# A change to a kernel

A Trainium2 kernel in raw Bass. Each change is traced through the code before it is run; then its result is given, and at the end why.

## The inputs

From the reference program:

~~~python
kernel_name = 'mk_lm_tower_d1_tok_ids512_r4_45e92a'
~~~

The reference program's inputs, by name, type and shape:

~~~text
x: int32 [32, 128]
L0_tok_W: float32 [128, 50257]
L0_tok_b: float32 [128]
L0_attn_W_qkv: float32 [128, 384]
L0_attn_b_qkv: float32 [384]
L0_attn_W_out: float32 [128, 128]
L0_attn_b_out: float32 [128]
L0_attn_decay_logits: float32 [8]
L0_attn_ln_g: float32 [128]
L0_attn_ln_b: float32 [128]
L0_ffn_Wgate: float32 [128, 32]
L0_ffn_bgate: float32 [32]
L0_ffn_Wg: float32 [32, 128, 256]
L0_ffn_bg: float32 [32, 256]
L0_ffn_Wu: float32 [32, 128, 256]
L0_ffn_bu: float32 [32, 256]
L0_ffn_Wd: float32 [32, 256, 128]
L0_ffn_bd: float32 [32, 128]
~~~

## The kernel

This version passes the check below. Parts that the changes do not touch are left out, as marked.

~~~python
from contextlib import ExitStack
import concourse.bass as bass
from concourse import mybir
F32 = mybir.dt.float32
BF16 = mybir.dt.bfloat16
I32 = mybir.dt.int32
U32 = mybir.dt.uint32
ALU = mybir.AluOpType
ACT = mybir.ActivationFunctionType
AXX = mybir.AxisListType.X
NOT_EQUAL = ALU.not_equal
P = 128
SEQS = 32
D = 128
HEADS = 8
HD = D // HEADS
E = 32
FF = 256
TOP = 2
TOK = SEQS * P
U = 2
UNITS = SEQS // U
W = U * P
REG = TOK + P
TILES = TOP * TOK // P + E
ROW = D + 2
# ... lines 27 to 29 left out
DEN_EPS = 1e-6
# ... lines 31 to 34 left out
BIAS_N = 2 * FF + D
def build(nc, ids, wt, rows, bqk, decay, wqkv, wout, wgate, wgu, wd, ebias, out):
    ctx = ExitStack()
    with ctx:
        def sb(name, shape, dt=F32):
            return ctx.enter_context(nc.sbuf_tensor(name, shape, dt))
# ... lines 41 to 45 left out
        y_dram = nc.dram_tensor("expert_rows", [TOP * TOK, D], F32, kind="Internal").ap()
        wgu_sb = sb("wgu_sb", [P, E * 2 * FF])
        wd_sb = sb("wd_sb", [P, E * 2 * D])
        wqkv_sb = sb("wqkv_sb", [P, 3 * D])
        wout_sb = sb("wout_sb", [P, D])
        wgate_sb = sb("wgate_sb", [P, E])
# ... lines 52 to 60 left out
        ident = sb("ident", [P, P])
        tri = sb("tri", [P, P], BF16)
        ones_bf = sb("ones_bf", [P, P], BF16)
# ... lines 64 to 66 left out
        iota_e = sb("iota_e", [P, E])
        eoff = sb("eoff", [P, E])
        tokid = sb("tokid", [P, TOP, SEQS], I32)
        pad_rows = sb("pad_rows", [P, PADS, ROW])
        bias_bf = sb("bias_bf", [P, BIAS_N + 2 * D], BF16)
# ... lines 72 to 77 left out
        nm1 = sb("nm1", [P, U])
        nm2 = sb("nm2", [P, U])
        nm3 = sb("nm3", [P, U])
        st1 = sb("st1", [P, U, 6])
        mv1 = sb("mv1", [P, U, 2])
# ... lines 83 to 89 stand in the diff
        kd = sb("kd", [P, 2, W])
        qeo = sb("qeo", [P, 2, U, 2, P])
        qd = sb("qd", [P, W])
        vx = sb("vx", [P, 2, U, HEADS, HD + 1])
        sm = sb("sm", [P, 4, U * 2, P])
        eb3 = sm[:, 0:2, :, :].rearrange("p b c d -> p (b c d)")[:, 0:BIAS_N + 2 * D]
        ebm = sm[:, 2:4, :, :].rearrange("p b c d -> p (b c d)")[:, 0:(BIAS_N + 2 * D) // 2].bitcast(BF16)
        den = sb("den", [P, U * HEADS])
        rec = sb("rec", [P, U * HEADS])
        o = sb("o", [P, U, D])
        oT = sb("oT", [P, W])
        aon = sb("aon", [P, U, D])
        hlb = sb("hlb", [P, U, D])
        st2 = sb("st2", [P, U, 6])
        mv2 = sb("mv2", [P, U, 2])
        ln2 = sb("ln2", [P, U])
        rs2 = sb("rs2", [P, U])
# ... lines 107 to 111 left out
        rr = sb("rr", [P, 2, TOP, U, ROW])
        x2T = sb("x2T", [P, W])
        lg = sb("lg", [P, U, E])
        mx = sb("mx", [P, U, 8])
        mi = sb("mi", [P, U, 8], U32)
        mif = sb("mif", [P, U, TOP])
        ls = sb("ls", [P, U, E + TOP])
        es = sb("es", [P, U, E + TOP])
        ssum = sb("ssum", [P, U])
        rsum = sb("rsum", [P, U])
        mk = sb("mk", [P, TOP, U, E])
        msum = sb("msum", [P, U, E], BF16)
        cum = sb("cum", [P, 2, E], BF16)
        mpair = sb("mpair", [P, E], BF16)
        rank = sb("rank", [P, U, E])
        slotp = sb("slotp", [P, TOP, U, E])
        slotf = sb("slotf", [P, TOP, U])
        slot = sb("slot", [P, 2, TOP, U], U32)
# ... lines 130 to 150 left out
        tab_e = sb("tab_e", [1, TILES], I32)
        tab_b = sb("tab_b", [1, TILES], I32)
        R = 8
# ... lines 154 to 163 left out
        bank = [ps(f"bank{i}", [P, 512]) for i in range(8)]
        sc_ps = bank[0:4]
        xnT_ps = bank[4][:, 0:W]
        v_ps = bank[4][:, W:2 * W]
        qk_ps = bank[5]
        nd_ps = bank[6][:, 0:U * HEADS * (HD + 1)].rearrange("p (a f) -> p a f", f=HD + 1)
        oT_ps = bank[6][:, 0:W]
        ao_ps = bank[6][:, W:2 * W]
        x2T_ps = bank[7][:, 0:W]
        lg_ps = bank[7][:, W:W + U * E]
        rk_ps = bank[7][:, W + U * E:W + 2 * U * E]
# ... lines 175 to 193 left out
        h_ready = sem("h_ready")
        nm1_ready = sem("nm1_ready")
        nm2_ready = sem("nm2_ready")
# ... lines 197 to 200 left out
        den_ready = sem("den_ready")
        o_ready = sem("o_ready")
        oT_made = sem("oT_made")
        aon_ready = sem("aon_ready")
        st1_ready = sem("st1_ready")
        mv1_ready = sem("mv1_ready")
        ln1_ready = sem("ln1_ready")
        rs1_ready = sem("rs1_ready")
        xn_ready = sem("xn_ready")
        xnT_made = sem("xnT_made")
        xnT_ready = sem("xnT_ready")
        qk_made = sem("qk_made")
        v_made = sem("v_made")
        act_qk = sem("act_qk")
        qk_ready = sem("qk_ready")
        v_ready = sem("v_ready")
        sc_made = sem("sc_made")
        sm_ready = sem("sm_ready")
        nd_made = sem("nd_made")
        rec_ready = sem("rec_ready")
        oT_ready = sem("oT_ready")
        ao_made = sem("ao_made")
        st2_ready = sem("st2_ready")
        mv2_ready = sem("mv2_ready")
        ln2_ready = sem("ln2_ready")
        rs2_ready = sem("rs2_ready")
# ... lines 227 to 232 left out
        rr0_ready = sem("rr0_ready")
        rr1_ready = [sem(f"rr1_ready{b}") for b in range(2)]
        x2T_made = sem("x2T_made")
        x2T_ready = sem("x2T_ready")
        lg_made = sem("lg_made")
        lg_ready = sem("lg_ready")
        mx_ready = sem("mx_ready")
        mi_ready = sem("mi_ready")
        mif_ready = sem("mif_ready")
# ... lines 242 to 246 left out
        mk_ready = sem("mk_ready")
        msum_ready = sem("msum_ready")
        mpair_ready = sem("mpair_ready")
        cum_ready = sem("cum_ready")
        rk_made = sem("rk_made")
        rank_ready = sem("rank_ready")
# ... lines 253 to 255 left out
        rows_out = [[sem(f"rows_out{b}{c}") for c in range(TOP * U)] for b in range(2)]
# ... lines 257 to 284 left out
        def stands_first(eng, passed):
            eng.wait_ge(passed, 1)
        def steps(eng, step, first, last):
            n = (last - first) // 2
            if n > 1:
                with eng.Fori(0, n) as t:
                    for k in range(2):
                        step(t * 2 + (first + k), (first + k) % 2)
            else:
                n = 0
# ... lines 295 to 308 stand in the diff
            sp.dma_start(rows_sb[:], rows.rearrange("(a n) -> a n", a=1).broadcast_to([P, ROWS_N])).then_inc(small_in, 16)
            sp.dma_start(bqk_sb[:], bqk).then_inc(small_in, 16)
            sp.dma_start(dl_sb[:], decay).then_inc(small_in, 16)
            sp.dma_start(wqkv_sb[:], wqkv).then_inc(small_in, 16)
            sp.dma_start(wout_sb[:], wout).then_inc(small_in, 16)
            sp.dma_start(wgate_sb[:], wgate).then_inc(small_in, 16)
# ... lines 315 to 322 left out
            for b in range(2):
                for c in range(TOP * U):
                    sp.wait_ge(rows_out[b][c], 16 * (UNITS // 2))
            sp.wait_ge(tab_ready, 2)
            sp.wait_ge(pads_out, 16 * 7)
            def load_tile(j, r, lap):
                row = sp.value_load(tab_b[0:1, bass.ds(j, 1)], min_val=0, max_val=DUMMY)
# ... lines 330 to 332 left out
                sp.dma_start(xs[:, r, :], xs_dram[bass.ds(row, P), :]).then_inc(xs_in[r], 16)
            for r in range(R):
                load_tile(r, r, None)
            with sp.Fori(1, TILES // R) as t:
                for r in range(R):
                    load_tile(t * R + r, r, t * R + (r + 1 - R))
            for r in range(R):
                sp.wait_ge(y_out[r], 16 * (TILES // R))
            y_t = y_dram.rearrange("(k t p) d -> p k t d", k=TOP, p=P)
            sp.wait_ge(gu_made, TILES)
# ... lines 343 to 347 left out
        def _(pool):
            n = [0]
            def made(ins):
                n[0] += 1
                ins.then_inc(pool_const, 1)
# ... lines 353 to 380 left out
            def gather(u, b, staged, count):
                pool.tensor_copy(ids_now[:, b, :], ids_sb[:, bass.ds(u * U, U)]).then_inc(staged, 1)
# ... lines 383 to 388 left out
            def add_b(b, arrived):
                for s in range(U):
                    pool.wait_ge(emb_in[b][s], 16 * arrived)
                pool.tensor_tensor(emb[:, b, :, :], emb[:, b, :, :],
                                   rows_sb[:, None, ROW_TOKB:ROW_TOKB + D].broadcast_to([P, U, D]), ALU.add).then_inc(emb_sum, 1)
            def add_lnb(i, b):
                pool.wait_ge(h_ready, i)
                if not isinstance(i, int) or i >= 2:
                    pool.wait_ge(h2_ready, i - 1)
                pool.tensor_tensor(hlb[:], h[:, b, :, :],
                                   rows_sb[:, None, ROW_LNB:ROW_LNB + D].broadcast_to([P, U, D]), ALU.add).then_inc(hlb_ready, 1)
            def scatter(b, count):
# ... lines 401 to 403 left out
                pool.wait_ge(rr1_ready[b], count)
                for k in range(TOP):
                    for s in range(U):
                        pool.indirect_dma_start(xs_dram, bass.IndirectOffsetOnAxis(ap=slot[:, b, k, s:s + 1], axis=0),
                                                rr[:, b, k, s, :], None).then_inc(rows_out[b][k * U + s], 16)
# ... lines 409 to 413 left out
            def step(i):
                if i + 1 < UNITS:
                    add_b((i + 1) % 2, (i + 1) // 2 + 1)
                if 1 <= i <= UNITS:
                    add_lnb(i, (i - 1) % 2)
                if i + 2 < UNITS:
                    pool.wait_ge(h_ready, i + 1)
                    gather_static(i + 2)
                if i >= 3:
                    scatter((i - 3) % 2, (i - 3) // 2 + 1)
# ... lines 424 to 427 left out
            for i in range(5):
                step(i)
            with pool.Fori(2, UNITS // 2 - 2) as t:
                for b in (1, 0):
# ... lines 432 to 434 left out
                    pool.wait_ge(h_ready, i + 1)
                    gather(i + 2, b, ids_staged[b], t)
                    scatter(1 - b, t)
            for i in range(UNITS - 3, UNITS + 3):
                step(i)
            pool.wait_ge(padidx_ready, 1)
            for k in range(4):
                pool.indirect_dma_start(xs_dram, bass.IndirectOffsetOnAxis(ap=padidx[:, k:k + 1], axis=0),
# ... lines 443 to 445 left out
            for k in range(2):
                pool.indirect_dma_start(xs_dram.rearrange("(n a) d -> n (a d)", a=PADS),
                                        bass.IndirectOffsetOnAxis(ap=padbidx[:, k:k + 1], axis=0),
                                        pad_rows[:].rearrange("p a d -> p (a d)"), None).then_inc(pads_out, 16)
            with pool.Fori(1, TILES // R + 1) as t:
                for r in range(R):
                    stands_first(pool, pool_const)
                    pool.wait_ge(y_ready[r], t)
                    pool.indirect_dma_start(y_dram, bass.IndirectOffsetOnAxis(ap=widx[:, r, 1:2].bitcast(U32), axis=0),
                                            ysb[:, r, :], None, bounds_check=TOP * TOK - 1, oob_is_err=False)\
                        .then_inc(y_out[r], 16)
        @block.scalar
        def _(act):
# ... lines 459 to 462 left out
            def rstd(var, ln, rs, mv_ready, ln_ready, rs_ready, u):
                act.wait_ge(mv_ready, u + 1)
                nc.scalar.activation(ln[:], var[:, :, 1], ACT.Ln, bias=eps_ln[:, 0:1]).then_inc(ln_ready, 1)
                act.wait_ge(ln_ready, u + 1)
                nc.scalar.activation(rs[:], ln[:], ACT.Exp, scale=-0.5).then_inc(rs_ready, 1)
            def make_h(u, b):
                act.wait_ge(emb_sum, u + 1)
                if later(u, 2):
                    act.wait_ge(hlb_ready, u - 1)
# ... lines 472 to 483 stand in the diff
                        for q in range(TOP * U):
                            if b == 0:
                                act.wait_ge(rows_out[b][q], 8 * i - 16)
                            else:
                                act.wait_ge(rows_out[b][q], 8 * i - 24)
                    for s in range(U):
                        ins = nc.scalar.activation(rr[:, b, 0, s, 0:D],
# ... lines 491 to 516 stand in the diff
                    for q in range(2):
                        nc.scalar.activation(relu_qk[:, q, :], qk_ps[:, q * W:(q + 1) * W], ACT.Relu,
# ... lines 519 to 534 stand in the diff
                if first:
                    act.wait_ge(qd_ready, i + 1)
                    if later(i, 2):
                        act.wait_ge(sc_made, 4 * i - 4)
                    for q in range(2):
# ... lines 540 to 545 stand in the diff
                    if later(i, 2):
                        act.wait_ge(aog_ready, i - 1)
                    for s in range(U):
# ... lines 549 to 555 stand in the diff
                act.wait_ge(xT_made, j + 1)
                if not isinstance(j, int) or j >= R:
                    act.wait_ge(gu_made, j - (R - 1))
                nc.scalar.activation(xT[:, r % R, :], xT_ps[r % 2], ACT.Copy).then_inc(xT_ready, 1)
            def silu(j, r):
                act.wait_ge(gu_made, j + 1)
                if not isinstance(j, int) or j >= 2:
# ... lines 563 to 565 left out
            with act.Fori(0, TILES // R - 1) as t:
                for r in range(R):
                    evac_xT_j = t * R + (r + 1)
                    act.wait_ge(xT_made, evac_xT_j + 1)
                    nc.scalar.activation(xT[:, (r + 1) % R, :], xT_ps[(r + 1) % 2], ACT.Copy).then_inc(xT_ready, 1)
                    act.wait_ge(gu_made, t * R + (r + 1))
                    nc.scalar.activation(sg[:, r % 2, :], gu_ps[r % 2][:, 0:FF], ACT.Silu).then_inc(sg_ready, 1)
            for j in range(TILES - R, TILES):
                if j + 1 < TILES:
# ... lines 575 to 581 left out
        def _(dve):
            V = nc.vector
            n = [0]
            def link(ins):
                n[0] += 1
                ins.then_inc(dve_const, 1)
                dve.wait_ge(dve_const, n[0])
            V.memset(eps_ln[:], LN_EPS)
            V.memset(vx[:], 1.0)
# ... lines 591 to 593 left out
            link(V.memset(bias_bf[:], 0.0))
            dve.wait_ge(act_const, 1)
            link(V.tensor_scalar_add(lam[:, 0:1], lam[:, 0:1], 1.0))
            link(V.reciprocal(lam[:, 1:2], lam[:, 0:1]))
            link(V.tensor_scalar(lam[:, 0:1], lam[:, 1:2], 0.01, 0.99, ALU.mult, ALU.add))
            for c in range(7):
                m = 1 << c
                link(V.tensor_scalar(decq[:, m:2 * m], decq[:, 0:m], lam[:, c % 2:c % 2 + 1], None, ALU.mult))
                link(V.tensor_tensor(lam[:, (c + 1) % 2:(c + 1) % 2 + 1], lam[:, c % 2:c % 2 + 1],
                                     lam[:, c % 2:c % 2 + 1], ALU.mult))
            link(V.reciprocal(deck[:], decq[:]))
# ... lines 605 to 607 left out
            link(V.tensor_scalar(par[:, 0:1], par[:, 1:2], -1.0, 1.0, ALU.mult, ALU.add))
            link(V.tensor_scalar_mul(decq[:], decq[:], 1.0 / float(HD) ** 0.5))
# ... lines 610 to 612 left out
            V.tensor_copy(bias_bf[0:32, :], ebm[0:32, :])
            link(V.tensor_tensor(eb3[q, :], eb3[q, :], ebm[q, :], ALU.subtract))
            link(V.tensor_copy(ebm[q, :], eb3[q, :]))
            V.tensor_copy(bias_bf[32:64, :], ebm[32:64, :])
            link(V.tensor_tensor(eb3[q, :], eb3[q, :], ebm[q, :], ALU.subtract))
            link(V.tensor_copy(bias_bf[64:96, :], eb3[64:96, :]))
            V.tensor_copy(sel[:], selp[:, :, None].broadcast_to([P, E, P])).then_inc(bias_ready, 1)
# ... lines 620 to 623 left out
            link(V.tensor_scalar(padsel[:], iota_e[:], pad_e[:, 0:1], None, ALU.is_equal))
            link(V.tensor_scalar(padq[:], padq[:], pad_q[:, 0:1], None, ALU.add))
            lng = rows_sb[:, None, ROW_LNG:ROW_LNG + D].broadcast_to([P, U, D])
            bgate = rows_sb[:, None, ROW_BGATE:ROW_BGATE + E].broadcast_to([P, U, E])
            def stats(src, st, mv, st_ready, mv_ready, u):
                for s in range(U):
                    ins = V.bn_stats(st[:, s, :], src(s))
                ins.then_inc(st_ready, 1)
                stands_first(dve, bias_ready)
                dve.wait_ge(st_ready, u)
                for s in range(U):
                    ins = V.bn_aggr(mv[:, s, :], st[:, s, :])
                ins.then_inc(mv_ready, 1)
            def later(i, k):
                return not isinstance(i, int) or i >= k
            def negmean(nm, mv, rs, rs_ready, nm_ready, u):
# ... lines 640 to 664 stand in the diff
                    V.tensor_tensor(lg[:], lg_ps.rearrange("p (s e) -> p s e", e=E), bgate, ALU.add).then_inc(lg_ready, 1)
                    stands_first(dve, bias_ready)
                    dve.wait_ge(lg_ready, i - 1)
                    for s in range(U):
                        V.max(mx[:, s, :], lg[:, s, :]).then_inc(mx_ready, 1)
                    dve.wait_ge(mx_ready, 2 * i - 2)
                    m1 = mx[:, :, 0:1]
                    V.tensor_tensor(ls[:, :, 0:E], lg[:], m1.broadcast_to([P, U, E]), ALU.subtract).then_inc(ls_ready, 1)
                    V.tensor_tensor(ls[:, :, E:E + TOP], mx[:, :, 0:TOP], m1.broadcast_to([P, U, TOP]),
# ... lines 674 to 704 stand in the diff
                    V.tensor_tensor(qd[:].rearrange("p (s l) -> p s l", l=P),
                                    qk[:, 0, :].rearrange("p (s l) -> p s l", l=P),
                                    decq[:, None, :].broadcast_to([P, U, P]), ALU.mult).then_inc(qd_ready, 1)
# ... lines 708 to 716 stand in the diff
                    dve.wait_ge(rr0_ready, i - 1)
# ... lines 718 to 740 stand in the diff
                if third:
                    dve.wait_ge(slotf_ready, i - 1)
                    V.tensor_copy(slot[:, b, :, :], slotf[:]).then_inc(slot_ready[b], 1)
                if second:
                    dve.wait_ge(aog_ready, i)
                    dve.wait_ge(hlb_ready, i)
                    V.tensor_tensor(h2[:, bass.ds(i * U - U, U), :], aog[:], hlb[:], ALU.add).then_inc(h2_ready, 1)
            def mask(g, u):
                dve.wait_ge(sc_made, u * 4 + (g + 1))
                if later(u, 1):
                    dve.wait_ge(nd_made, u)
                V.tensor_tensor(sm[:, g, :, :], sc_ps[g][:].rearrange("p (a l) -> p a l", l=P),
                                causal[:, None, :].broadcast_to([P, 2 * U, P]), ALU.mult).then_inc(sm_ready, 1)
            skewed(dve, step)
            k = [0]
            def tstep(ins):
                k[0] += 1
                ins.then_inc(tab_step, 1)
# ... lines 759 to 761 left out
            tstep(V.tensor_tensor(padrow_f[:], cnt[:], eoff[:], ALU.add))
            tstep(V.tensor_tensor(padrow_f[:], padrow_f[:], padsel[:], ALU.mult))
            tstep(V.tensor_reduce(padbase[:], padrow_f[:], AXX, ALU.add))
            V.tensor_scalar(padidx[:], padq[:], padbase[:, 0:1], None, ALU.add).then_inc(padidx_ready, 1)
# ... lines 766 to 769 left out
            V.tensor_scalar(padbidx[:], padq[:, 0:2], padblk[:, 0:1], None, ALU.add).then_inc(padidx_ready, 1)
# ... lines 771 to 774 left out
            tstep(V.tensor_tensor_scan(endt[:], onesf[:], ntf[:], 0.0, ALU.mult, ALU.add))
            tstep(V.tensor_scalar(passed[:], endt[:], tileno[:, 0:1], None, ALU.is_le))
            tstep(V.tensor_tensor(passn[:], passed[:], ntf[:], ALU.mult))
            tstep(V.tensor_reduce(tab[:, 0:1], passed[:], AXX, ALU.add))
            tstep(V.tensor_reduce(tab[:, 1:2], passn[:], AXX, ALU.add))
# ... lines 780 to 782 left out
            tstep(V.tensor_tensor(tab[:, 1:2], tab[:, 1:2], tab[:, 2:3], ALU.add))
# ... lines 784 to 787 left out
            V.tensor_copy(tab_e[:], tab_ps[0:1, 0:TILES]).then_inc(tab_ready, 1)
            V.tensor_copy(tab_b[:], tab_ps[0:1, P:P + TILES]).then_inc(tab_ready, 1)
# ... lines 790 to 795 left out
            def gate(t, r):
                j = t * R + r
                dve.wait_ge(sg_ready, j + 1)
                if later(j, 2):
                    dve.wait_ge(hT_made, j - 1)
                V.tensor_tensor(hh[:, r % 2, :], gu_ps[r % 2][:, FF:2 * FF], sg[:, r % 2, :], ALU.mult).then_inc(hh_ready, 1)
            def evac_hT(t, r):
                j = t * R + r
                dve.wait_ge(hT_made, j + 1)
                if later(j, 2):
                    dve.wait_ge(y_made, j - 1)
                V.tensor_copy(hT[:, r % 2, :], hT_ps[r % 2]).then_inc(hT_ready, 1)
            def evac_y(t, r):
                j = t * R + r
                dve.wait_ge(y_made, j + 1)
                V.tensor_scalar(ysb[:, r % R, :], y_ps[r % 2], widx[:, r % R, 0:1], None, ALU.mult).then_inc(y_ready[r % R], 1)
            def estep(t, r, full):
                if full or r + 1 < TILES:
                    copy_widx(t, r + 1)
                if full or r < TILES:
                    gate(t, r)
                if full or 0 <= r - 1 < TILES:
                    evac_hT(t, r - 1)
                if full or 0 <= r - 2 < TILES:
                    evac_y(t, r - 2)
            copy_widx(0, 0)
            for j in range(R):
                estep(0, j, False)
            with dve.Fori(1, TILES // R - 1) as t:
                for r in range(R):
                    estep(t, r, True)
            for j in range(TILES - R, TILES + 2):
                estep(0, j, False)
            for c in range(SEQS // CB):
# ... lines 830 to 832 left out
                V.tensor_tensor(ya[:, q, :], ya[:, q, :], h2[:, q, :], ALU.add).then_inc(sum1_ready, 1)
                dve.wait_ge(sum1_ready, c + 1)
                V.tensor_tensor(yb[:, q, :], ya[:, q, :], yb[:, q, :], ALU.add).then_inc(sum_ready, 1)
        @block.tensor
        def _(pe):
            M = nc.tensor.matmul
            def later(i, k):
                return not isinstance(i, int) or i >= k
# ... lines 841 to 860 stand in the diff
                        pe.wait_ge(rank_ready, i - 2)
# ... lines 862 to 891 stand in the diff
                        pe.wait_ge(aon_ready, i - 1)
                    for g in range(4):
                        pe.wait_ge(sm_ready, 4 * i + (g - 3))
                        for s in range(U):
                            for q in range(2):
# ... lines 897 to 912 stand in the diff
                    if later(i, 3):
                        pe.wait_ge(cum_ready, i - 2)
# ... lines 915 to 920 stand in the diff
            M(cnt_ps, ones_bf[:], cum[:, (UNITS + 1) % 2, :], start=True, stop=True).then_inc(cnt_made, 1)
            pe.wait_ge(tab_step, TAB_STEPS)
            for q in range(2):
                ins = M(tab_ps[0:1, q * P:(q + 1) * P], tab[:, q:q + 1], ident[:], start=True, stop=True)
            ins.then_inc(tab_made, 1)
            pe.wait_ge(tab_ready, 2)
            pe.wait_ge(experts_in, 16 * 12)
            def trans_x(t, r):
                j = t * R + r
                pe.wait_ge(xs_in[r % R], lap(t, r) * 16)
# ... lines 931 to 939 stand in the diff
                M(gu_ps[r % 2][:], xT[:, r % R, :], wgu_sb[:, bass.ds(e * (2 * FF), 2 * FF)], start=True, stop=False)
                M(gu_ps[r % 2][:], sel[:, bass.ds(e, 1), :].rearrange("p a t -> p (a t)"), bias_bf[:, 0:2 * FF],
                  start=False, stop=True).then_inc(gu_made, 1)
            def trans_h(t, r):
                j = t * R + r
                pe.wait_ge(hh_ready, j + 1)
                if later(j, 2):
                    pe.wait_ge(hT_ready, j - 1)
# ... lines 948 to 956 stand in the diff
                for q in range(2):
                    M(y_ps[r % 2], hT[:, r % 2, q * P:(q + 1) * P], wd_sb[:, bass.ds(e * (2 * D) + q * D, D)],
# ... lines 959 to 981 stand in the diff
    from concourse.bass_utils import run_bass_kernel_spmd
    a = {k: np.ascontiguousarray(v) for k, v in inputs.items()}
    b_qkv = a["L0_attn_b_qkv"]
    attn_bias = np.zeros((E, 2 * D), np.float32)
    attn_bias[0, :D] = b_qkv[2 * D:]
    attn_bias[0, D:] = a["L0_attn_b_out"]
    arrays = {
# ... lines 989 to 993 left out
        "decay": np.ascontiguousarray(np.broadcast_to(a["L0_attn_decay_logits"][:, None], (HEADS, HD)).reshape(D, 1)),
# ... lines 995 to 1008 left out
~~~

## The check

Each version is built for the chip and then run in the instruction-level simulator with its race detector on. The run must end, and the outputs must be finite and agree with the reference within bounds. A version can fail by a data race, a semaphore race, a deadlock, NaN or inf, wrong values, a read of memory that it has not written, or a refusal by the build. The simulator fills memory that was never written with NaN and refuses most reads of bytes that still belong to an earlier tile.

## Change 1, to the kernel above

~~~diff
--- before.py
+++ after.py
@@ -83,7 +83,7 @@
         ln1 = sb("ln1", [P, U])
         rs1 = sb("rs1", [P, U])
         xn = sb("xn", [P, U, D])
-        xnT = sb("xnT", [P, W])
+        xnT = sb("xnT", [P, 2, W])
         relu_qk = sb("relu_qk", [P, 2, W])
         exp_qk = sb("exp_qk", [P, 2, W])
         qk = sb("qk", [P, 2, W])
@@ -295,14 +295,15 @@
             for i in range(first + 2 * n, last):
                 step(i, i % 2)
         def skewed(eng, step):
-            step(0, 0, True, False, False)
-            step(1, 1, True, True, False)
-            step(2, 0, True, True, True)
-            step(3, 1, True, True, True)
-            steps(eng, lambda i, b: step(i, b, True, True, True), 4, UNITS - 1)
-            step(UNITS - 1, (UNITS - 1) % 2, True, True, True)
-            step(UNITS, UNITS % 2, False, True, True)
-            step(UNITS + 1, (UNITS + 1) % 2, False, False, True)
+            step(-1, 1, True, False, False, False)
+            step(0, 0, True, True, False, False)
+            step(1, 1, True, True, True, False)
+            step(2, 0, True, True, True, True)
+            step(3, 1, True, True, True, True)
+            steps(eng, lambda i, b: step(i, b, True, True, True, True), 4, UNITS - 1)
+            step(UNITS - 1, (UNITS - 1) % 2, False, True, True, True)
+            step(UNITS, UNITS % 2, False, False, True, True)
+            step(UNITS + 1, (UNITS + 1) % 2, False, False, False, True)
         @block.sync
         def _(sp):
             sp.dma_start(ids_sb[:], ids).then_inc(ids_in, 16)
@@ -472,12 +473,12 @@
                 nc.scalar.activation(h[:, b, :, :], emb[:, b, :, :], ACT.Copy, scale=EMB_SCALE).then_inc(h_ready, 1)
             def later(i, k):
                 return not isinstance(i, int) or i >= k
-            def step(i, b, first, second, third):
+            def step(i, b, norm, first, second, third):
                 c = 1 - b
                 if third:
                     rstd(mv3, ln3, rs3, mv3_ready, ln3_ready, rs3_ready, i - 2)
-                if first:
-                    rstd(mv1, ln1, rs1, mv1_ready, ln1_ready, rs1_ready, i)
+                if norm:
+                    make_h(i + 1, c)
                 if third:
                     act.wait_ge(nm3_ready, i - 1)
                     if later(i, 4):
@@ -491,26 +492,18 @@
                                                    h2[:, bass.ds(i * U + (s - 2 * U), 1), :].rearrange("p a d -> p (a d)"),
                                                    ACT.Identity, bias=nm3[:, s:s + 1], scale=rs3[:, s:s + 1])
                     ins.then_inc(rr0_ready, 1)
-                if first:
-                    act.wait_ge(nm1_ready, i + 1)
-                    if later(i, 1):
-                        act.wait_ge(xnT_made, i)
-                    for s in range(U):
-                        ins = nc.scalar.activation(xn[:, s, :], h[:, b, s, :], ACT.Identity, bias=nm1[:, s:s + 1],
+                    act.wait_ge(x2T_made, i - 1)
+                    nc.scalar.activation(x2T[:], x2T_ps, ACT.Copy).then_inc(x2T_ready, 1)
+                if norm:
+                    rstd(mv1, ln1, rs1, mv1_ready, ln1_ready, rs1_ready, i + 1)
+                    act.wait_ge(nm1_ready, i + 2)
+                    if later(i, 0):
+                        act.wait_ge(xnT_made, i + 1)
+                    for s in range(U):
+                        ins = nc.scalar.activation(xn[:, s, :], h[:, c, s, :], ACT.Identity, bias=nm1[:, s:s + 1],
                                                    scale=rs1[:, s:s + 1])
                     ins.then_inc(xn_ready, 1)
-                if third:
-                    act.wait_ge(x2T_made, i - 1)
-                    nc.scalar.activation(x2T[:], x2T_ps, ACT.Copy).then_inc(x2T_ready, 1)
                 if first:
-                    act.wait_ge(xnT_made, i + 1)
-                    nc.scalar.activation(xnT[:], xnT_ps, ACT.Copy).then_inc(xnT_ready, 1)
-                if third:
-                    act.wait_ge(rr0_ready, i - 1)
-                    nc.scalar.activation(rr[:, b, 1, :, 0:D], rr[:, b, 0, :, 0:D], ACT.Copy).then_inc(rr1_ready[b], 1)
-                if first:
-                    if not (isinstance(i, int) and i == UNITS - 1):
-                        make_h(i + 1, c)
                     act.wait_ge(qk_made, i + 1)
                     if later(i, 1):
                         act.wait_ge(qk_ready, i)
@@ -519,16 +512,14 @@
                                              bias=bqk_sb[:, q:q + 1]).then_inc(act_qk, 1)
                         nc.scalar.activation(exp_qk[:, q, :], qk_ps[:, q * W:(q + 1) * W], ACT.Exp,
                                              bias=bqk_sb[:, q:q + 1]).then_inc(act_qk, 1)
-                    act.wait_ge(v_made, i + 1)
-                    if later(i, 2):
-                        act.wait_ge(nd_made, i - 1)
-                    for s in range(U):
-                        ins = nc.scalar.activation(vx[:, b, s, :, 0:HD],
-                                                   v_ps[:, s * D:(s + 1) * D].rearrange("p (a f) -> p a f", f=HD), ACT.Copy)
-                    ins.then_inc(v_ready, 1)
                 if third:
                     act.wait_ge(ls_ready, 2 * i - 2)
                     nc.scalar.activation(es[:], ls[:], ACT.Exp).then_inc(es_ready, 1)
+                    act.wait_ge(rr0_ready, i - 1)
+                    nc.scalar.activation(rr[:, b, 1, :, 0:D], rr[:, b, 0, :, 0:D], ACT.Copy).then_inc(rr1_ready[b], 1)
+                if norm:
+                    act.wait_ge(xnT_made, i + 2)
+                    nc.scalar.activation(xnT[:, c, :], xnT_ps, ACT.Copy).then_inc(xnT_ready, 1)
                 if second:
                     act.wait_ge(oT_made, i)
                     nc.scalar.activation(oT[:], oT_ps, ACT.Copy).then_inc(oT_ready, 1)
@@ -540,6 +531,13 @@
                         ins = nc.scalar.activation(qeo[:, b, :, q, :], qd[:].rearrange("p (s l) -> p s l", l=P), ACT.Copy,
                                                    scale=par[:, q:q + 1])
                     ins.then_inc(qeo_ready, 1)
+                    act.wait_ge(v_made, i + 1)
+                    if later(i, 2):
+                        act.wait_ge(nd_made, i - 1)
+                    for s in range(U):
+                        ins = nc.scalar.activation(vx[:, b, s, :, 0:HD],
+                                                   v_ps[:, s * D:(s + 1) * D].rearrange("p (a f) -> p a f", f=HD), ACT.Copy)
+                    ins.then_inc(v_ready, 1)
                 if second:
                     rstd(mv2, ln2, rs2, mv2_ready, ln2_ready, rs2_ready, i - 1)
                     act.wait_ge(nm2_ready, i)
@@ -549,7 +547,6 @@
                         ins = nc.scalar.activation(aon[:, s, :], ao_ps[:, s * D:(s + 1) * D], ACT.Identity,
                                                    bias=nm2[:, s:s + 1], scale=rs2[:, s:s + 1])
                     ins.then_inc(aon_ready, 1)
-            make_h(0, 0)
             skewed(act, step)
             nc.scalar.preload_act_table(ACT.Silu)
             def evac_xT(j, r):
@@ -640,25 +637,26 @@
                 dve.wait_ge(rs_ready, u)
                 V.scalar_tensor_tensor(out=nm[:], in0=mv[:, :, 0], scalar=-1.0, in1=rs[:], op0=ALU.mult,
                                        op1=ALU.mult).then_inc(nm_ready, 1)
-            def step(i, b, first, second, third):
+            def step(i, b, norm, first, second, third):
                 c = 1 - b
                 if third:
                     dve.wait_ge(h2_ready, i - 1)
                     stats(lambda s: h2[:, bass.ds(i * U + (s - 2 * U), 1), :].rearrange("p a d -> p (a d)"),
                           st3, mv3, st3_ready, mv3_ready, i - 1)
-                if first:
-                    dve.wait_ge(h_ready, i + 1)
-                    stats(lambda s: h[:, b, s, :], st1, mv1, st1_ready, mv1_ready, i + 1)
                 if second:
                     mask(0, i - 1)
                 if third:
                     negmean(nm3, mv3, rs3, rs3_ready, nm3_ready, i - 1)
                 if second:
                     mask(1, i - 1)
-                if first:
-                    negmean(nm1, mv1, rs1, rs1_ready, nm1_ready, i + 1)
+                if norm:
+                    dve.wait_ge(h_ready, i + 2)
+                    stats(lambda s: h[:, c, s, :], st1, mv1, st1_ready, mv1_ready, i + 2)
                 if second:
                     mask(2, i - 1)
+                if norm:
+                    negmean(nm1, mv1, rs1, rs1_ready, nm1_ready, i + 2)
+                if second:
                     mask(3, i - 1)
                 if third:
                     dve.wait_ge(lg_made, i - 1)
@@ -674,31 +672,14 @@
                                     ALU.subtract).then_inc(ls_ready, 1)
                     for s in range(U):
                         V.max_index(mi[:, s, :], mx[:, s, :], lg[:, s, :]).then_inc(mi_ready, 1)
-                if second:
-                    dve.wait_ge(nd_made, i)
-                    V.tensor_scalar_add(den[:], nd_ps[:, :, HD], DEN_EPS).then_inc(den_ready, 1)
-                if third:
-                    dve.wait_ge(mi_ready, 2 * i - 2)
-                    V.tensor_copy(mif[:], mi[:, :, 0:TOP]).then_inc(mif_ready, 1)
-                if second:
-                    dve.wait_ge(den_ready, i)
-                    V.reciprocal(rec[:], den[:]).then_inc(rec_ready, 1)
-                if third:
-                    dve.wait_ge(mif_ready, i - 1)
-                    for k in range(TOP):
-                        V.tensor_tensor(mk[:, k, :, :], iota_e[:, None, :].broadcast_to([P, U, E]),
-                                        mif[:, :, k:k + 1].broadcast_to([P, U, E]), ALU.is_equal).then_inc(mk_ready, 1)
-                if second:
-                    dve.wait_ge(rec_ready, i)
-                    V.tensor_tensor(o[:].rearrange("p s (a f) -> p (s a) f", f=HD), nd_ps[:, :, 0:HD],
-                                    rec[:, :, None].broadcast_to([P, U * HEADS, HD]), ALU.mult).then_inc(o_ready, 1)
-                if third:
-                    dve.wait_ge(mk_ready, 2 * i - 2)
-                    V.tensor_tensor(msum[:], mk[:, 0, :, :], mk[:, 1, :, :], ALU.add).then_inc(msum_ready, 1)
                 if first:
                     dve.wait_ge(act_qk, 4 * i + 4)
                     V.scalar_tensor_tensor(out=qk[:], in0=exp_qk[:], scalar=1.0, in1=relu_qk[:],
                                            op0=ALU.min, op1=ALU.add).then_inc(qk_ready, 1)
+                if third:
+                    dve.wait_ge(mi_ready, 2 * i - 2)
+                    V.tensor_copy(mif[:], mi[:, :, 0:TOP]).then_inc(mif_ready, 1)
+                if first:
                     dve.wait_ge(qk_ready, i + 1)
                     if later(i, 1):
                         dve.wait_ge(qeo_ready, i)
@@ -708,9 +689,21 @@
                     V.tensor_tensor(kd[:, b, :].rearrange("p (s l) -> p s l", l=P),
                                     qk[:, 1, :].rearrange("p (s l) -> p s l", l=P),
                                     deck[:, None, :].broadcast_to([P, U, P]), ALU.mult).then_inc(kd_ready, 1)
-                if second:
-                    dve.wait_ge(ao_made, i)
-                    stats(lambda s: ao_ps[:, s * D:(s + 1) * D], st2, mv2, st2_ready, mv2_ready, i)
+                if third:
+                    dve.wait_ge(mif_ready, i - 1)
+                    for k in range(TOP):
+                        V.tensor_tensor(mk[:, k, :, :], iota_e[:, None, :].broadcast_to([P, U, E]),
+                                        mif[:, :, k:k + 1].broadcast_to([P, U, E]), ALU.is_equal).then_inc(mk_ready, 1)
+                    dve.wait_ge(mk_ready, 2 * i - 2)
+                    V.tensor_tensor(msum[:], mk[:, 0, :, :], mk[:, 1, :, :], ALU.add).then_inc(msum_ready, 1)
+                if second:
+                    dve.wait_ge(nd_made, i)
+                    V.tensor_scalar_add(den[:], nd_ps[:, :, HD], DEN_EPS).then_inc(den_ready, 1)
+                    dve.wait_ge(den_ready, i)
+                    V.reciprocal(rec[:], den[:]).then_inc(rec_ready, 1)
+                    dve.wait_ge(rec_ready, i)
+                    V.tensor_tensor(o[:].rearrange("p s (a f) -> p (s a) f", f=HD), nd_ps[:, :, 0:HD],
+                                    rec[:, :, None].broadcast_to([P, U * HEADS, HD]), ALU.mult).then_inc(o_ready, 1)
                 if third:
                     dve.wait_ge(es_ready, i - 1)
                     V.tensor_reduce(ssum[:], es[:, :, 0:E], AXX, ALU.add).then_inc(ssum_ready, 1)
@@ -718,23 +711,26 @@
                     V.tensor_copy(rr[:, b, :, :, D + 1].bitcast(I32), tokid[:, :, bass.ds(i * U - 2 * U, U)])
                     dve.wait_ge(ssum_ready, i - 1)
                     V.reciprocal(rsum[:], ssum[:]).then_inc(rsum_ready, 1)
-                if second:
-                    negmean(nm2, mv2, rs2, rs2_ready, nm2_ready, i)
-                if third:
+                    dve.wait_ge(rk_made, i - 1)
+                    V.tensor_tensor(rank[:], rk_ps.rearrange("p (s e) -> p s e", e=E),
+                                    eoff[:, None, :].broadcast_to([P, U, E]), ALU.add).then_inc(rank_ready, 1)
                     dve.wait_ge(rsum_ready, i - 1)
                     V.tensor_tensor(rr[:, b, :, :, D].rearrange("p k s -> p s k"), es[:, :, E:E + TOP],
                                     rsum[:, :, None].broadcast_to([P, U, TOP]), ALU.mult).then_inc(w_ready[b], 1)
-                    dve.wait_ge(rk_made, i - 1)
-                    V.tensor_tensor(rank[:], rk_ps.rearrange("p (s e) -> p s e", e=E),
-                                    eoff[:, None, :].broadcast_to([P, U, E]), ALU.add).then_inc(rank_ready, 1)
                     V.tensor_tensor(mpair[:], msum[:, 0, :], msum[:, 1, :], ALU.add).then_inc(mpair_ready, 1)
                     dve.wait_ge(rank_ready, i - 1)
                     for k in range(TOP):
                         V.tensor_tensor(slotp[:, k, :, :], rank[:], mk[:, k, :, :], ALU.mult).then_inc(slotp_ready, 1)
                     dve.wait_ge(mpair_ready, i - 1)
                     V.tensor_tensor(cum[:, b, :], cum[:, c, :], mpair[:], ALU.add).then_inc(cum_ready, 1)
+                if second:
+                    dve.wait_ge(ao_made, i)
+                    stats(lambda s: ao_ps[:, s * D:(s + 1) * D], st2, mv2, st2_ready, mv2_ready, i)
+                if third:
                     dve.wait_ge(slotp_ready, 2 * i - 2)
                     V.tensor_reduce(slotf[:], slotp[:], AXX, ALU.add).then_inc(slotf_ready, 1)
+                if second:
+                    negmean(nm2, mv2, rs2, rs2_ready, nm2_ready, i)
                 if second:
                     dve.wait_ge(aon_ready, i)
                     V.tensor_tensor(aog[:], aon[:], lng, ALU.mult).then_inc(aog_ready, 1)
@@ -841,20 +837,19 @@
             pe.wait_ge(small_in, 16 * 6)
             pe.wait_ge(pool_const, CONST_POOL)
             pe.wait_ge(bias_ready, 1)
-            def step(i, b, first, second, third):
+            def step(i, b, norm, first, second, third):
                 c = 1 - b
                 if second:
                     pe.wait_ge(kd_ready, i)
                     pe.wait_ge(qeo_ready, i)
                     if later(i, 2):
                         pe.wait_ge(sm_ready, 4 * i - 4)
-                    for s in range(U):
-                        for g in range(4):
+                    for g in range(4):
+                        for s in range(U):
                             rows_g = slice(32 * g, 32 * g + 32)
                             ins = M(sc_ps[g][:, s * 2 * P:(s + 1) * 2 * P], kd[rows_g, c, s * P:(s + 1) * P],
                                     qeo[rows_g, c, s, :, :].rearrange("p q l -> p (q l)"), start=True, stop=True)
-                            if s == U - 1:
-                                ins.then_inc(sc_made, 1)
+                        ins.then_inc(sc_made, 1)
                 if third:
                     pe.wait_ge(rr0_ready, i - 1)
                     if later(i, 3):
@@ -862,30 +857,17 @@
                     for s in range(U):
                         ins = nc.tensor.transpose(x2T_ps[:, s * P:(s + 1) * P], rr[:, b, 0, s, 0:D], ident[:])
                     ins.then_inc(x2T_made, 1)
-                if first:
-                    pe.wait_ge(xn_ready, i + 1)
-                    if later(i, 1):
-                        pe.wait_ge(v_ready, i)
-                    for s in range(U):
-                        ins = nc.tensor.transpose(xnT_ps[:, s * P:(s + 1) * P], xn[:, s, :], ident[:])
-                    ins.then_inc(xnT_made, 1)
-                if third:
-                    pe.wait_ge(x2T_ready, i - 1)
-                    for s in range(U):
-                        ins = M(lg_ps[:, s * E:(s + 1) * E], x2T[:, s * P:(s + 1) * P], wgate_sb[:], start=True, stop=True)
-                    ins.then_inc(lg_made, 1)
                 if first:
                     pe.wait_ge(xnT_ready, i + 1)
                     if later(i, 1):
                         pe.wait_ge(act_qk, 4 * i)
-                    M(qk_ps[:, 0:W], wqkv_sb[:, 0:D], xnT[:], start=True, stop=True)
-                    M(qk_ps[:, W:2 * W], wqkv_sb[:, D:2 * D], xnT[:], start=True, stop=True).then_inc(qk_made, 1)
-                    for s in range(U):
-                        M(v_ps[:, s * D:(s + 1) * D], xnT[:, s * P:(s + 1) * P], wqkv_sb[:, 2 * D:3 * D],
-                          start=True, stop=False)
-                        ins = M(v_ps[:, s * D:(s + 1) * D], ones_bf[0:96, :], bias_bf[0:96, BIAS_N:BIAS_N + D],
-                                start=False, stop=True)
-                    ins.then_inc(v_made, 1)
+                    M(qk_ps[:, 0:W], wqkv_sb[:, 0:D], xnT[:, b, :], start=True, stop=True)
+                    M(qk_ps[:, W:2 * W], wqkv_sb[:, D:2 * D], xnT[:, b, :], start=True, stop=True).then_inc(qk_made, 1)
+                if third:
+                    pe.wait_ge(x2T_ready, i - 1)
+                    for s in range(U):
+                        ins = M(lg_ps[:, s * E:(s + 1) * E], x2T[:, s * P:(s + 1) * P], wgate_sb[:], start=True, stop=True)
+                    ins.then_inc(lg_made, 1)
                 if second:
                     pe.wait_ge(v_ready, i)
                     if later(i, 2):
@@ -897,16 +879,15 @@
                                 ins = M(nd_ps[:, s * HEADS + 2 * g + q, :], sm[:, g, 2 * s + q, :],
                                         vx[:, c, s, 2 * g + q, :], start=True, stop=True)
                     ins.then_inc(nd_made, 1)
-                    pe.wait_ge(o_ready, i)
-                    for s in range(U):
-                        ins = nc.tensor.transpose(oT_ps[:, s * P:(s + 1) * P], o[:, s, :], ident[:])
-                    ins.then_inc(oT_made, 1)
-                    pe.wait_ge(oT_ready, i)
-                    for s in range(U):
-                        M(ao_ps[:, s * D:(s + 1) * D], oT[:, s * P:(s + 1) * P], wout_sb[:], start=True, stop=False)
-                        ins = M(ao_ps[:, s * D:(s + 1) * D], ones_bf[0:96, :], bias_bf[0:96, BIAS_N + D:BIAS_N + 2 * D],
-                                start=False, stop=True)
-                    ins.then_inc(ao_made, 1)
+                if norm:
+                    pe.wait_ge(xn_ready, i + 2)
+                    if later(i, 0):
+                        pe.wait_ge(xnT_ready, i + 1)
+                    if later(i, 1):
+                        pe.wait_ge(v_ready, i)
+                    for s in range(U):
+                        ins = nc.tensor.transpose(xnT_ps[:, s * P:(s + 1) * P], xn[:, s, :], ident[:])
+                    ins.then_inc(xnT_made, 1)
                 if third:
                     pe.wait_ge(msum_ready, i - 1)
                     pe.wait_ge(lg_ready, i - 1)
@@ -915,6 +896,27 @@
                     M(rk_ps, tri[:], msum[:].rearrange("p s e -> p (s e)"), start=True, stop=False)
                     M(rk_ps.rearrange("p (s e) -> p s e", e=E), ones_bf[:], cum[:, c:c + 1, :].broadcast_to([P, U, E]), start=False, stop=False)
                     M(rk_ps[:, E:2 * E], ones_bf[:], msum[:, 0, :], start=False, stop=True).then_inc(rk_made, 1)
+                if second:
+                    pe.wait_ge(o_ready, i)
+                    for s in range(U):
+                        ins = nc.tensor.transpose(oT_ps[:, s * P:(s + 1) * P], o[:, s, :], ident[:])
+                    ins.then_inc(oT_made, 1)
+                if first:
+                    if later(i, 1):
+                        pe.wait_ge(v_ready, i)
+                    for s in range(U):
+                        M(v_ps[:, s * D:(s + 1) * D], xnT[:, b, s * P:(s + 1) * P], wqkv_sb[:, 2 * D:3 * D],
+                          start=True, stop=False)
+                        ins = M(v_ps[:, s * D:(s + 1) * D], ones_bf[0:96, :], bias_bf[0:96, BIAS_N:BIAS_N + D],
+                                start=False, stop=True)
+                    ins.then_inc(v_made, 1)
+                if second:
+                    pe.wait_ge(oT_ready, i)
+                    for s in range(U):
+                        M(ao_ps[:, s * D:(s + 1) * D], oT[:, s * P:(s + 1) * P], wout_sb[:], start=True, stop=False)
+                        ins = M(ao_ps[:, s * D:(s + 1) * D], ones_bf[0:96, :], bias_bf[0:96, BIAS_N + D:BIAS_N + 2 * D],
+                                start=False, stop=True)
+                    ins.then_inc(ao_made, 1)
             skewed(pe, step)
             pe.wait_ge(cum_ready, UNITS)
             pe.wait_ge(rank_ready, UNITS)
@@ -931,9 +933,10 @@
                 if later(j, 2):
                     pe.wait_ge(xT_ready, j - 1)
                 nc.tensor.transpose(xT_ps[r % 2], xs[:, r % R, 0:D], ident[:]).then_inc(xT_made, 1)
-            def gate_up(t, r):
+            def expert(t, r):
+                return pe.value_load(tab_e[0:1, bass.ds(t * R + r, 1)], min_val=0, max_val=E - 1)
+            def gate_up(t, r, e):
                 j = t * R + r
-                e = pe.value_load(tab_e[0:1, bass.ds(j, 1)], min_val=0, max_val=E - 1)
                 pe.wait_ge(xT_ready, j + 1)
                 if later(j, 2):
                     pe.wait_ge(hh_ready, j - 1)
@@ -948,9 +951,8 @@
                 for q in range(2):
                     ins = nc.tensor.transpose(hT_ps[r % 2][:, q * P:(q + 1) * P], hh[:, r % 2, q * P:(q + 1) * P], ident[:])
                 ins.then_inc(hT_made, 1)
-            def down(t, r):
+            def down(t, r, e):
                 j = t * R + r
-                e = pe.value_load(tab_e[0:1, bass.ds(j, 1)], min_val=0, max_val=E - 1)
                 pe.wait_ge(hT_ready, j + 1)
                 if later(j, 2):
                     pe.wait_ge(y_ready[(r - 2) % R], lap(t, r - 2))
@@ -959,23 +961,31 @@
                       start=(q == 0), stop=False)
                 M(y_ps[r % 2], sel[:, bass.ds(e, 1), :].rearrange("p a t -> p (a t)"), bias_bf[:, 2 * FF:BIAS_N],
                   start=False, stop=True).then_inc(y_made, 1)
-            def estep(t, r, full):
+            def estep(t, r, full, e, more):
+                e_down = e_next = None
                 if full or r + 1 < TILES:
                     trans_x(t, r + 1)
                 if full or r < TILES:
-                    gate_up(t, r)
+                    gate_up(t, r, e)
                 if full or 0 <= r - 1 < TILES:
                     trans_h(t, r - 1)
+                if more:
+                    e_next = expert(t, r + 1)
                 if full or 0 <= r - 2 < TILES:
-                    down(t, r - 2)
+                    e_down = expert(t, r - 2)
+                    down(t, r - 2, e_down)
+                return e_next
             trans_x(0, 0)
+            e = expert(0, 0)
             for j in range(R):
-                estep(0, j, False)
+                e = estep(0, j, False, e, j < R - 1)
             with pe.Fori(1, TILES // R - 1) as t:
+                e = expert(t, 0)
                 for r in range(R):
-                    estep(t, r, True)
+                    e = estep(t, r, True, e, r < R - 1)
+            e = expert(0, TILES - R)
             for j in range(TILES - R, TILES + 2):
-                estep(0, j, False)
+                e = estep(0, j, False, e, j < TILES - 1)
 def kernel(**inputs):
     import numpy as np
     import concourse.bacc as bacc
~~~

### Trace

1. The diff, in order.
- `xnT` becomes `[P, 2, W]`, adding W*4 = 1024 bytes per partition.
- `skewed` gains a `norm` flag and a step -1, and norm work runs one unit ahead.
- ACT: `make_h(i + 1, c)`, `rstd(mv1...)`, `xn` and the `xnT` copy move under `norm`. The `x2T`, `rr1` and `vx` evacuations move.
- DVE: stats1/negmean1 are for unit i+1. The qk/qd/kd, mask, rank, den/rec/o and stats2 work is reordered.
- PE: scores loop g outside s. The transposes into `xnT_ps` (bank 4) move after nd, the v matmuls (bank 4) after the oT transposes, and ao after v.
- Expert phase: the `tab_e` load leaves `gate_up` and is passed as `e`.

2. Trip ranges. UNITS = 16. Step -1 has b=1, c=0 and produces unit 0 in `h[:, 0]` and `xnT[:, 0, :]`. Step 0 reads `xnT[:, b, :]` with b=0, the same slot. `steps` covers 4 to 14: n = 5 pairs (4..13), then 14. Step 14 prepares unit 15 and step 15 has `norm` False. Every unit is prepared exactly once. Counts at step i: `h_ready, i + 2`, `mv1_ready, i + 2`, `nm1_ready, i + 2`, `xnT_made, i + 2`. At i=-1 each is 1, at i=14 each is 16. These close.

3. Can step -1 or 0 hang? ACT at -1: `make_h(0, 0)`, where `later(0, 2)` is false, then rstd waits `mv1_ready` 1. DVE gives stats and negmean for count 1, ACT gives xn, PE transposes after `xn_ready` 1, and ACT copies. At step 0 ACT waits `xnT_made` 1 before overwriting `xn`, which was met. PE at step 0 waits `xnT_ready` 1, does qk(0), waits `xn_ready` 2 and `xnT_ready` 1, then transposes unit 1. No circle.

4. Middle trip, i = 6, for deadlock. ACT: rstd3 (DVE stats3 is first), then make_h(7), which needs `hlb_ready` 6. Pool's `add_lnb(6)` needs `h_ready` 6 and `h2_ready` 5, both from earlier steps. ACT then waits nm3, which DVE gives after mask 0, and PE scores depend only on step 5. After rr0, PE gives x2T. Next rstd1 has stats1, which follows mask 1. Then `qk_made` 7: PE's qk needs `xnT_ready` 7 (step 5) and `act_qk` 24. Then `ls_ready` 10: PE's lg needs `x2T_ready` 5, already given. Then `xnT_made` 8: PE nd needs the four masks, `v_ready` 6 and `aon_ready` 5.
DVE's qk needs `act_qk` 28, given before ACT waits on xnT. msum precedes o, so PE's rk and then oT proceed. ACT copies oT, makes qeo from `qd_ready` 7, and waits `v_made` 7. PE's v precedes ao, and DVE's stats2 waits `ao_made` 6. DVE's rank waits `rk_made` 5, which PE gives before oT. negmean2 is after slotf and ACT's rstd2 does not need slotf. No circle.

5. WAR on `xnT`. ACT at step i writes slot c, whose last readers are qk(i-1) and v(i-1), both issued on PE in step i-1 ahead of the transposes ACT waits for (`xnT_made, i + 2`). The Trainium skill (TensorE: Matmul & The Clock Gate) says matmuls complete in program order. Closed.

6. WAR on `h[:, c]`. make_h(i+1) replaces unit i-1. Pool's reader is covered by `act.wait_ge(hlb_ready, u - 1)` = i. The DVE reader finished before nm1 for that unit. ACT's own xn(i-1) read finished before `xnT_made` i, waited in step i-1 before xn(i). Closed.

7. Score loop. Bank g gets rows 32g from two matmuls, and `ins.then_inc(sc_made, 1)` follows s=1. Order is g=0..3, so `sc_made >= u*4+g+1` still means bank g is finished. Different row tiles go to different banks. `sm_ready, 4 * i - 4` frees all four. Closed.

8. `vx[:, b]` last reader is nd for unit i-2, `nd_made` i-1, and that wait moved along. `kd[:, b]` was read by scores in step i-1; DVE's mask(3, i-1) already waited on `sc_made` 4i, which is later still. `qd` waits `qeo_ready, i`. `es` is rewritten only after `ls_ready` 2i-2, which DVE signals after the previous step's reads. Closed.

9. Bank 7: rk waits `lg_ready, i - 1` after DVE read lg, and lg waits `x2T_ready, i - 1`. The transposes keep `rank_ready, i - 2`. Bank 6: oT waits `o_ready`, ao waits `oT_ready`. Each PE write follows the other engine's last read of that bank.

10. Bank 4 holds `xnT_ps = bank[4][:, 0:W]` and `v_ps = bank[4][:, W:2 * W]`. Does every PE write there follow the last ACT read? The transposes for unit i+1 wait `xnT_ready, i + 1` and `v_ready, i`, so both earlier reads are finished. Next on PE in this bank is v(i), guarded only by `if later(i, 1): pe.wait_ge(v_ready, i)`. The ACT read in question is `nc.scalar.activation(xnT[:, c, :], xnT_ps, ACT.Copy)` for unit i+1, signalling `xnT_ready` i+2. Nothing on PE before v(i) waits for i+2: the qk wait is i+1, the transpose wait is i+1. Previously v(i) followed `pe.wait_ge(xnT_ready, i + 1)` of its own unit's copy, the only read then outstanding.

11. Could another wait imply it? Between the transposes and v(i), PE waits for `msum_ready` i-1, `lg_ready` i-1, the cum count and `o_ready` i. DVE reaches `o` after `act_qk` 4i+4, `mi_ready`, `nd_made` i and `rec_ready`. On ACT, `act_qk` 4i+4 comes before the xnT copy; `es_ready`, also before it, is awaited by DVE only after `o`. `oT_ready` i would imply the copy, but it is waited after v(i), in front of ao. So nothing orders them. At step 0 there is not even an `o_ready` wait: transposes for unit 1, then v(0) at once, while `xnT_made` 2 releases the ACT copy.

12. Does disjoint width save it? Bytes are disjoint (0:256 against 256:512 fp32), but both touch bank 4 in all 128 partitions. The Trainium skill's PSUM page says a TensorE write and a ScalarE read in one bank × quadrant collide even at disjoint columns, and guards go by bank. In step 0 ACT may still be on the four qk activations while v(0) runs, so physical overlap depends on timing; an unordered pair is nevertheless present in every step 0..14.

13. Expert phase. TILES = 96. Steps 0..7 pass e on, `more` false at 7. Each Fori trip reloads `expert(t, 0)`, and the tail loads `expert(0, 88)`. At j=94 it loads 95; at 95 and beyond `e` is None, and `gate_up` is skipped from 96. `down` loads its own r-2. Values are right. Register room cannot be formed from the printed lines.

14. Weighing. Counts, slots and waits otherwise close, and no cycle was found. The fault is the missing order between ACT's read of `xnT_ps` (unit i+1) and PE's write of `v_ps` (unit i) in bank 4, first present in step 0. The forecast is a PSUM bank conflict reported as a race. What remains uncertain is whether the detector works by order or by actual overlap.

Verdict before the run: it fails with a data race (chance of passing: 17 in 100).

### Result

The version failed with a data race.

~~~text
PsumBankConflict: PSUM bank conflict (core 0): Activation READ(bank4) and the earlier PE WRITE(bank4) both use PSUM bank 4, partitions 0-31, and nothing orders them: the earlier instruction is PE instruction #10 and engine Activation is only synchronized with PE instructions through #6.
Prior Instruction I-2827 :  PE Matmult out=[dt.float32@bank4_set+384:[[512, 128], [1, 128]]] in=[dt.bfloat16@bias_bf_set+640:[[896, 96], [1, 128]], dt.bfloat16@ones_bf_set:[[128, 96], [1, 128]]] start_tensor_calc=False stop_tensor_calc=True tile_size=(128, 128) tile_position=(0, 0)  update:S[v_made]++1
Current Instruction I-907 : ACT Activation wait:S[xnT_made]>=2 out=[dt.float32@xnT_set+256:[[512, 128], [1, 256]]] in=[dt.float32@bank4_set:[[512, 128], [1, 256]], 0, 1, 0] func=ActivationFunctionType.Copy  update:S[xnT_ready]++1
~~~

## Trying a fix

Steps 10 to 12 found this: at step 0, I-907 is the `xnT_ps` copy of unit 1 (`xnT_made` 2), and PE #10, I-2827, the last `v_ps` matmul of unit 0. ACT is synchronized only through PE #6. `v` needs `xnT_ready` i + 2.

~~~diff
--- before.py
+++ after.py
@@ -903,4 +903,6 @@
                     ins.then_inc(oT_made, 1)
                 if first:
+                    if norm:
+                        pe.wait_ge(xnT_ready, i + 2)
                     if later(i, 1):
                         pe.wait_ge(v_ready, i)
~~~

Every v(i) now follows ACT's read of bank 4 for unit i+1. The copy needs only `xnT_made` i + 2 and earlier work, none of it behind v(i), so no circle forms. Step 15 has `norm` False and thus never asks for count 17; `xnT_ready` 16 was already met in step 14. Printed waits cover the other banks. A second fault, hidden because the first run stopped in step 0, is the remaining risk, chiefly in left-out lines or the expert phase. Chance of passing: 87 in 100.

The patched version passed the check.

The run confirms the one added wait, counts included; the patched version was not run on a chip. The patch cures the fault. Given up is the overlap of the `v_ps` matmuls with ACT's copy of the next unit.

## Why change 1 failed

The PSUM page of the Trainium skill sets the rule by bank × quadrant: a TensorE write and a ScalarE read must be ordered even at disjoint columns. Before the change, v(i) stood behind its own unit's `xnT_ready`, and the next transposes waited for `v_ready`, so the accesses of PE and ACT to bank 4 were ordered. After it, the transposes for unit i+1 come ahead of v(i), and v(i) does not wait for ACT's copy of them.

A run on a chip could go wrong where the accesses overlap: the page measures the pair as `PSUM_COLLISION`, status 1004, with wrong data read. This kernel on a chip is not run.

The trace in hindsight. The deciding steps are 10 and 11: they name this pair, the missing wait and step 0; step 12 adds the rule by bank.

Step 13 is false where it says "at 95 and beyond `e` is None". The call at j=94 has `more` true (94 < 95) and returns `expert(0, 95)`, so `e` at 95 is that value and `gate_up` uses it; `e` is None only from 96.

The result settles step 14's doubt: the message objects that "nothing orders them", so lack of order is enough. Register room, left open in step 13, did not stop the build, and the expert phase passes unchanged in the patched version.

To carry over. When a software-pipelining change moves a matmul or transpose past another that shares its PSUM bank, check by bank and quadrant that each TensorE write is ordered against every other engine's access there, whatever the columns, including in the first step, where `later(...)` drops waits.
